# Input prefetch across the three phases through a shared x buffer, with the attention square scratch folded into the convolution accumulator and the lone-key activations moved

A Trainium2 kernel in raw Bass, reviewed for correctness before it was run.

## The reference

~~~python
import numpy as np
import jax
import jax.numpy as jnp
def _softmax(x, axis=-1):
    return jax.nn.softmax(x, axis=axis)
def _gelu(x):
    return jax.nn.gelu(x, approximate=True)
def _silu(x):
    return jax.nn.silu(x)
def _sigmoid(x):
    return jax.nn.sigmoid(x)
def _layernorm(x, axis=-1, eps=1e-05):
    m = jnp.mean(x, axis=axis, keepdims=True)
    v = jnp.var(x, axis=axis, keepdims=True)
    return (x - m) / jnp.sqrt(v + eps)
def _scatter_add(tgt, idx, src, axis=0):
    return tgt.at[idx].add(src)
def _segment_sum(src, seg, n):
    return jax.ops.segment_sum(src, seg, n)
kernel_name = 'mk_macaron_d1_jaxref_r4_be4fd2'
def setup_inputs(seed: int=0):
    np.random.seed(seed)
    _w = jnp.asarray
    def _L0_attn_setup():
        import jax, jax.numpy as jnp
        import numpy as np
        from jax.scipy.linalg import solve_triangular
        HID = 256
        H = 4
        D = HID // H
        P = H * D
        KW = 4
        C = 64
        EPS = 1e-05
        def _dwconv_silu(x, w):
            y = jax.lax.conv_general_dilated(x.transpose(0, 2, 1), w, window_strides=(1,), padding=[(KW - 1, 0)], feature_group_count=P, dimension_numbers=('NCH', 'OIH', 'NCH'))
            return jax.nn.silu(y).transpose(0, 2, 1)
        def _forward(x, Wq, Wk, Wv, Wb, conv_q_w, conv_k_w, conv_v_w, rms_w, Wo):
            B, L, _ = x.shape
            nc = L // C
            dt = x.dtype
            q = _dwconv_silu(x @ Wq, conv_q_w).reshape(B, L, H, D)
            k = _dwconv_silu(x @ Wk, conv_k_w).reshape(B, L, H, D)
            v = _dwconv_silu(x @ Wv, conv_v_w).reshape(B, L, H, D)
            q = q / jnp.linalg.norm(q, axis=-1, keepdims=True)
            k = k / jnp.linalg.norm(k, axis=-1, keepdims=True)
            beta = jax.nn.sigmoid(x @ Wb)
            def to_chunks(t):
                return t.transpose(0, 2, 1, 3).reshape(B, H, nc, C, D).transpose(2, 0, 1, 3, 4)
            Qc = to_chunks(q) * D ** (-0.5)
            Kc = to_chunks(k)
            Vc = to_chunks(v)
            Bc = beta.transpose(0, 2, 1).reshape(B, H, nc, C, 1).transpose(2, 0, 1, 3, 4)
            I32 = jnp.eye(C, dtype=jnp.float32)
            M = jnp.tril(jnp.ones((C, C), dt))
            def step(S, ch):
                Q, K, V, bt = ch
                Kb = K * bt
                Vb = V * bt
                A = jnp.eye(C, dtype=dt) + jnp.tril(jnp.einsum('bhcd,bhed->bhce', Kb, K), -1)
                T = solve_triangular(A.astype(jnp.float32), jnp.broadcast_to(I32, A.shape), lower=True).astype(dt)
                W = T @ Kb
                U = T @ Vb
                St = S.swapaxes(-1, -2)
                mid = U - W @ St
                O = Q @ St + jnp.einsum('bhcd,bhed->bhce', Q, K) * M @ mid
                S_new = S + mid.swapaxes(-1, -2) @ K
                return (S_new, O)
            S0 = jnp.zeros((B, H, D, D), dt)
            S, Os = jax.lax.scan(step, S0, (Qc, Kc, Vc, Bc))
            o = Os.transpose(1, 0, 3, 2, 4).reshape(B, L, H, D)
            o = o * jax.lax.rsqrt(jnp.mean(o * o, axis=-1, keepdims=True) + EPS) * rms_w
            o = o.reshape(B, L, P) @ Wo
            return (o, S)
        def _reference_tuple_inner(x, Wq, Wk, Wv, Wb, conv_q_w, conv_k_w, conv_v_w, rms_w, Wo):
            return _forward(x, Wq, Wk, Wv, Wb, conv_q_w, conv_k_w, conv_v_w, rms_w, Wo)
        key = jax.random.key(seed)
        ks = jax.random.split(key, 10)
        B, L = (4, 1024)
        f32 = jnp.float32
        return {'x': jax.random.normal(ks[0], (B, L, HID), f32), 'Wq': jax.random.normal(ks[1], (HID, P), f32) * 0.02, 'Wk': jax.random.normal(ks[2], (HID, P), f32) * 0.02, 'Wv': jax.random.normal(ks[3], (HID, P), f32) * 0.02, 'Wb': jax.random.normal(ks[4], (HID, H), f32) * 0.02, 'conv_q_w': jax.random.normal(ks[5], (P, 1, KW), f32) * 0.2, 'conv_k_w': jax.random.normal(ks[6], (P, 1, KW), f32) * 0.2, 'conv_v_w': jax.random.normal(ks[7], (P, 1, KW), f32) * 0.2, 'rms_w': jnp.ones((D,), f32), 'Wo': jax.random.normal(ks[8], (P, HID), f32) * 0.02}
    _L0_attn_in = _L0_attn_setup()
    def _L0_ffn_setup():
        import jax, jax.numpy as jnp
        import numpy as np
        TOP_K = 2
        key = jax.random.key(seed)
        k_x, k_g, k_w1, k_w2, k_w3 = jax.random.split(key, 5)
        B, S, D, H, E = (2, 128, 256, 128, 8)
        x = jax.random.normal(k_x, (B, S, D), dtype=jnp.float32)
        gate_w = jax.random.normal(k_g, (D, E), dtype=jnp.float32) * D ** (-0.5)
        w1 = jax.random.normal(k_w1, (E, D, H), dtype=jnp.float32) * 0.02
        w2 = jax.random.normal(k_w2, (E, H, D), dtype=jnp.float32) * 0.02
        w3 = jax.random.normal(k_w3, (E, D, H), dtype=jnp.float32) * 0.02
        return {'x': x, 'gate_w': gate_w, 'w1': w1, 'w2': w2, 'w3': w3}
    _L0_ffn_in = _L0_ffn_setup()
    _d = {'L0_attn_x': _L0_attn_in['x'], 'L0_attn_Wq': _L0_attn_in['Wq'], 'L0_attn_Wk': _L0_attn_in['Wk'], 'L0_attn_Wv': _L0_attn_in['Wv'], 'L0_attn_Wb': _L0_attn_in['Wb'], 'L0_attn_conv_q_w': _L0_attn_in['conv_q_w'], 'L0_attn_conv_k_w': _L0_attn_in['conv_k_w'], 'L0_attn_conv_v_w': _L0_attn_in['conv_v_w'], 'L0_attn_rms_w': _L0_attn_in['rms_w'], 'L0_attn_Wo': _L0_attn_in['Wo'], 'L0_ffn_gate_w': _L0_ffn_in['gate_w'], 'L0_ffn_w1': _L0_ffn_in['w1'], 'L0_ffn_w2': _L0_ffn_in['w2'], 'L0_ffn_w3': _L0_ffn_in['w3']}
    _x0 = _d['L0_attn_x']
    _d['L0_attn_x'] = jax.random.normal(jax.random.fold_in(jax.random.key(seed), 1), (2, 4096, 256), dtype=_x0.dtype)
    del _x0
    return _d
def reference(L0_attn_x, L0_attn_Wq, L0_attn_Wk, L0_attn_Wv, L0_attn_Wb, L0_attn_conv_q_w, L0_attn_conv_k_w, L0_attn_conv_v_w, L0_attn_rms_w, L0_attn_Wo, L0_ffn_gate_w, L0_ffn_w1, L0_ffn_w2, L0_ffn_w3):
    def _L0_attn_ref(x, Wq, Wk, Wv, Wb, conv_q_w, conv_k_w, conv_v_w, rms_w, Wo):
        import jax, jax.numpy as jnp
        import numpy as np
        from jax.scipy.linalg import solve_triangular
        HID = 256
        H = 4
        D = HID // H
        P = H * D
        KW = 4
        C = 64
        EPS = 1e-05
        def _dwconv_silu(x, w):
            y = jax.lax.conv_general_dilated(x.transpose(0, 2, 1), w, window_strides=(1,), padding=[(KW - 1, 0)], feature_group_count=P, dimension_numbers=('NCH', 'OIH', 'NCH'))
            return jax.nn.silu(y).transpose(0, 2, 1)
        def _forward(x, Wq, Wk, Wv, Wb, conv_q_w, conv_k_w, conv_v_w, rms_w, Wo):
            B, L, _ = x.shape
            nc = L // C
            dt = x.dtype
            q = _dwconv_silu(x @ Wq, conv_q_w).reshape(B, L, H, D)
            k = _dwconv_silu(x @ Wk, conv_k_w).reshape(B, L, H, D)
            v = _dwconv_silu(x @ Wv, conv_v_w).reshape(B, L, H, D)
            q = q / jnp.linalg.norm(q, axis=-1, keepdims=True)
            k = k / jnp.linalg.norm(k, axis=-1, keepdims=True)
            beta = jax.nn.sigmoid(x @ Wb)
            def to_chunks(t):
                return t.transpose(0, 2, 1, 3).reshape(B, H, nc, C, D).transpose(2, 0, 1, 3, 4)
            Qc = to_chunks(q) * D ** (-0.5)
            Kc = to_chunks(k)
            Vc = to_chunks(v)
            Bc = beta.transpose(0, 2, 1).reshape(B, H, nc, C, 1).transpose(2, 0, 1, 3, 4)
            I32 = jnp.eye(C, dtype=jnp.float32)
            M = jnp.tril(jnp.ones((C, C), dt))
            def step(S, ch):
                Q, K, V, bt = ch
                Kb = K * bt
                Vb = V * bt
                A = jnp.eye(C, dtype=dt) + jnp.tril(jnp.einsum('bhcd,bhed->bhce', Kb, K), -1)
                T = solve_triangular(A.astype(jnp.float32), jnp.broadcast_to(I32, A.shape), lower=True).astype(dt)
                W = T @ Kb
                U = T @ Vb
                St = S.swapaxes(-1, -2)
                mid = U - W @ St
                O = Q @ St + jnp.einsum('bhcd,bhed->bhce', Q, K) * M @ mid
                S_new = S + mid.swapaxes(-1, -2) @ K
                return (S_new, O)
            S0 = jnp.zeros((B, H, D, D), dt)
            S, Os = jax.lax.scan(step, S0, (Qc, Kc, Vc, Bc))
            o = Os.transpose(1, 0, 3, 2, 4).reshape(B, L, H, D)
            o = o * jax.lax.rsqrt(jnp.mean(o * o, axis=-1, keepdims=True) + EPS) * rms_w
            o = o.reshape(B, L, P) @ Wo
            return (o, S)
        def _reference_tuple_inner(x, Wq, Wk, Wv, Wb, conv_q_w, conv_k_w, conv_v_w, rms_w, Wo):
            return _forward(x, Wq, Wk, Wv, Wb, conv_q_w, conv_k_w, conv_v_w, rms_w, Wo)
        return _reference_tuple_inner(x, Wq, Wk, Wv, Wb, conv_q_w, conv_k_w, conv_v_w, rms_w, Wo)[0]
    def _L0_ffn_ref(x, gate_w, w1, w2, w3):
        import jax, jax.numpy as jnp
        import numpy as np
        TOP_K = 2
        B, S, D = x.shape
        E = gate_w.shape[1]
        xf = x.reshape(B * S, D)
        T = B * S
        logits = xf @ gate_w
        scores = jax.nn.softmax(logits, axis=-1)
        top_scores, top_idx = jax.lax.top_k(scores, TOP_K)
        scale = jnp.zeros((T, E), dtype=x.dtype).at[jnp.arange(T)[:, None], top_idx].set(top_scores)
        xs = scale.T[:, :, None] * xf[None, :, :]
        h = jax.nn.silu(jnp.einsum('etd,edh->eth', xs, w1)) * jnp.einsum('etd,edh->eth', xs, w3)
        y = jnp.einsum('eth,ehd->etd', h, w2)
        out = y.sum(axis=0)
        return out.reshape(B, S, D)
    x = L0_attn_x
    x = x + 0.5 * _L0_ffn_ref(_layernorm(x, axis=-1), L0_ffn_gate_w, L0_ffn_w1, L0_ffn_w2, L0_ffn_w3)
    x = x + _L0_attn_ref(_layernorm(x, axis=-1), L0_attn_Wq, L0_attn_Wk, L0_attn_Wv, L0_attn_Wb, L0_attn_conv_q_w, L0_attn_conv_k_w, L0_attn_conv_v_w, L0_attn_rms_w, L0_attn_Wo)
    x = x + 0.5 * _L0_ffn_ref(_layernorm(x, axis=-1), L0_ffn_gate_w, L0_ffn_w1, L0_ffn_w2, L0_ffn_w3)
    return x
_drawn_inputs = setup_inputs
def setup_inputs(seed=0):
    import zlib
    import numpy as np
    out = dict(_drawn_inputs(seed))
    spreads = {'L0_attn_rms_w': (1.0, 0.2)}
    factors = {'L0_ffn_gate_w': 8.0, 'L0_ffn_w1': 8.0, 'L0_ffn_w2': 8.0, 'L0_ffn_w3': 8.0}
    for name, (base, spread) in spreads.items():
        noise = np.random.default_rng([zlib.crc32(name.encode()), seed]).standard_normal(out[name].shape)
        drawn = base * np.exp(spread * noise) if base else spread * noise
        out[name] = jnp.asarray(drawn.astype(out[name].dtype))
    for name, factor in factors.items():
        out[name] = (out[name] * factor).astype(out[name].dtype)
    return out
~~~

## The kernel before

This version passed the check below.

Parts that the change does not touch are left out, as marked.

~~~python
from contextlib import ExitStack
from types import SimpleNamespace
import concourse.bass as bass
from concourse import mybir
P = 128
B, L, DM = 2, 4096, 256
NT = B * L // P
KC = DM // P
E, HF = 8, 128
TPB = 4
TB = TPB * P
H, D, KW = 4, 64, 4
PR = H // 2
NB = NT // TPB
EPS = 1e-5
F32 = mybir.dt.float32
F32R = mybir.dt.float32r
ALU = mybir.AluOpType
ACT = mybir.ActivationFunctionType
AX = mybir.AxisListType
def wait(eng, sem, value):
    if not (isinstance(value, int) and value <= 0):
# ... lines 23 to 29 left out
        body(i, 0, None)
        body(i, 1, None)
    body(count // 2 - 1, 0, count - 2)
    body(count // 2 - 1, 1, count - 1)
def allocate_weights(ctx, nc):
    def sb(n, shape, dt=F32):
        return ctx.enter_context(nc.sbuf_tensor(n, shape, dt))
    return SimpleNamespace(
        w1s=sb("w1s", [P, 2, KC, E, HF], F32R), w3s=sb("w3s", [P, 2, KC, E, HF], F32R),
        w2s=sb("w2s", [P, 2, E, DM], F32R), gws=sb("gws", [P, KC, 2, E], F32R),
        wqkv=sb("wqkv", [P, 2, KC, 3, DM], F32R), wbs=sb("wbs", [P, 2, KC, H], F32R),
        wos=sb("wos", [P, 2, PR, DM], F32R), taps=sb("taps", [P, 3, PR, KW]),
        ident=sb("ident", [P, P]))
def ffn(nc, name, src, dst, s_dram, kept, fresh=None):
    ctx = ExitStack()
    with ctx:
        def sb(n, shape, dt=F32):
            return ctx.enter_context(nc.sbuf_tensor(f"{name}_{n}", shape, dt))
        def sem(n):
            return ctx.enter_context(nc.semaphore(f"{name}_{n}"))
        w1s, w3s, w2s, gws, ident = kept.w1s, kept.w3s, kept.w2s, kept.gws, kept.ident
        if fresh:
            stage = sb("stage", [P, 2, E * DM])
            gstage = sb("gstage", [P, KC, E])
            astage = stage[:, 1].rearrange("p (j c d) -> p j c d", j=4, c=KC)
            bstage = sb("bstage", [P, KC, H])
            rms2 = sb("rms2", [P, 1])
        mhalf = sb("mhalf", [P, TPB])
        xin = sb("xin", [P, 2, TPB, DM])
        stats = sb("stats", [P, TPB, 6])
        mv = sb("mv", [P, TPB, 2])
        var_eps = sb("var_eps", [P, TPB])
        rstd = sb("rstd", [P, TPB])
        xn = sb("xn", [P, TPB, DM])
        xhi = sb("xhi", [P, 2, KC, TB], F32R)
        xlo = sb("xlo", [P, 2, KC, TB], F32R)
        lgT = sb("lgT", [2 * E, TB])
        lg = sb("lg", [P, TPB, E])
        lmax = sb("lmax", [P, TPB])
        lsub = sb("lsub", [P, TPB, E])
        lexp = sb("lexp", [P, TPB, E])
# ... lines 71 to 82 left out
        hlo = sb("hlo", [P, 4, TB], F32R)
        xres = sb("xres", [P, TPB, DM])
        def pt(n, shape):
            return ctx.enter_context(nc.psum_tensor(f"{name}_{n}", shape, F32))
        up = pt("up", [P, 2, 2, TB])
        yb = pt("yb", [P, TPB, DM])
        tr = pt("tr", [P, KC, TB])
        if fresh:
# ... lines 91 to 126 left out
        CH = 7
# ... lines 128 to 140 left out
        def _(sp):
            def load_x(m, i, c):
                wait(sp, xn_ready, m - 1)
                sp.dma_start(xin[:, c % 2], x_v[m]).then_inc(x_loaded[c % 2], 16)
            def load_res(n):
                wait(sp, stored, 16 * n)
# ... lines 147 to 158 left out
                      .then_inc(scB_loaded[h], 16)
            def load_attention_weights():
                sp.wait_ge(w_lo, 3)
                for j, w in enumerate((fresh.wk, fresh.wv, fresh.wq, fresh.wo)):
                    sp.dma_start(astage[:, j], w.rearrange("(c p) n -> p c n", p=P)).then_inc(attn_loaded, 16)
                sp.dma_start(bstage[:], fresh.wb.rearrange("(c p) n -> p c n", p=P)).then_inc(attn_loaded, 16)
                for j, w in enumerate((fresh.ck, fresh.cv, fresh.cq)):
                    sp.dma_start(kept.taps[:, j], w.rearrange("(r p) o k -> p r (o k)", p=P)).then_inc(attn_loaded, 16)
                for h in range(2):
                    sp.dma_start(rms2[h * D:(h + 1) * D, :], fresh.rms_w.rearrange("(d o) -> d o", o=1))\
                      .then_inc(attn_loaded, 16)
            if fresh:
                sp.dma_start(gstage[:], fresh.gate_w.rearrange("(c p) e -> p c e", p=P)).then_inc(s_w[0], 16)
            load_x(0, 0, 0)
            load_x(1, 0, 1)
            for k, (w, _) in enumerate(sets):
                if k == 2:
                    sp.wait_ge(w_lo, 2)
                o = stage[:, k % 2].rearrange("p (c e h) -> p c e h", c=KC, e=E) if k < 2 else \
                    stage[:, 0].rearrange("p (e d) -> p e d", e=E)
                if k < 2:
                    for q in range(KC):
                        sp.dma_start(o[:, q], w[:, q]).then_inc(s_w[1], 16)
                        sp.wait_ge(s_w[1], 16 * (2 * k + q + 1))
                else:
                    sp.dma_start(o, w).then_inc(s_w[1], 16)
            load_res(0)
            spread(0, 0)
            def body(i, c, n):
                n = 2 * i + c if n is None else n
                if not (isinstance(n, int) and n == 0):
                    store(n - 1)
                    load_res(n)
                if not (isinstance(n, int) and n + 2 >= NB):
                    load_x(n + 2, i, c + 2)
                if not (isinstance(n, int) and n + 1 >= NB):
                    spread(n + 1, c + 1)
                if fresh and isinstance(n, int) and n == 0:
                    load_attention_weights()
            blocks_of(sp, body, NB)
            store(NB - 1)
            sp.wait_ge(stored, 16 * NB)
        @block.tensor
        def _(pe):
            TERMS = [(0, 0), (0, 1), (1, 0)]
            def transposes(m):
                pe.wait_ge(xn_ready, m + 1)
                wait(pe, scT_copied, m)
                for j in range(TPB):
                    for q in range(KC):
                        last = pe.transpose(tr[:, q, j * P:(j + 1) * P], xn[:, j, q * P:(q + 1) * P], ident[:])
                last.then_inc(xT_done, 1)
            def logits(m, c):
# ... lines 212 to 218 left out
            def logits_back(m):
                pe.wait_ge(lgT_copied, m + 1)
                pass_by(pe, passed)
                for j in range(TPB):
                    last = pe.transpose(tr[:, 1, 2 * j * E:2 * (j + 1) * E], lgT[:, j * P:(j + 1) * P],
                                        ident[0:2 * E, 0:2 * E])
                last.then_inc(lg_done, 1)
            def scales_up(m):
                pe.wait_ge(scale_ready, m + 1)
                for j in range(TPB):
                    last = pe.transpose(tr[0:E, 0, j * P:(j + 1) * P], scale[:, j, :], ident[:])
                last.then_inc(scT_done, 1)
            def expert_up(n, c, k):
# ... lines 232 to 266 left out
            for k in range(2):
                expert_up(0, 0, k)
            if not fresh:
                scales_up(0)
            def body(i, c, n):
                n = 2 * i + c if n is None else n
                first, last = isinstance(n, int) and n == 0, isinstance(n, int) and n + 1 >= NB
                for k in range(E):
                    if k == 3 and not last:
                        logits_back(n + 1)
                    if not (first and k < 2):
                        expert_up(n, c, k)
                    if k >= 2:
                        expert_down(n, k - 2)
                    elif not first:
                        expert_down(n - 1, E + k - 2)
                    if not last:
                        if k == 0:
                            transposes(n + 1)
                        if k == 1:
                            logits(n + 1, c + 1)
                        if k == 5:
                            scales_up(n + 1)
            blocks_of(pe, body, NB)
            expert_down(NB - 1, E - 2)
            expert_down(NB - 1, E - 1)
        @block.vector
        def _(dve):
            def ln_stats(m, c, i):
                dve.wait_ge(x_loaded[c % 2], 16 * (i + c // 2 + 1))
                wait(dve, rstd_ready, m)
                wait(dve, xn_ready, m)
                for j in range(TPB):
                    dve.bn_stats(stats[:, j, :], xin[:, c % 2, j, :]).then_inc(stats_part, 1)
                dve.wait_ge(stats_part, TPB * (m + 1))
                pass_by(dve, passed)
                for j in range(TPB):
                    last = dve.bn_aggr(mv[:, j, :], stats[:, j, :])
                last.then_inc(stats_ready, 1)
            def normalize(m, c):
                dve.wait_ge(rstd_ready, m + 1)
                wait(dve, xT_done, m)
                for j in range(TPB):
                    last = dve.tensor_scalar(xn[:, j, :], xin[:, c % 2, j, :], mv[:, j, 0:1], rstd[:, j:j + 1],
                                             ALU.subtract, ALU.mult)
                last.then_inc(xn_ready, 1)
            def low_part(m, c):
                dve.wait_ge(xhi_ready, m + 1)
# ... lines 315 to 320 left out
            def minus_max(m):
                dve.wait_ge(lg_done, m + 1)
                parts = tr[:, 1, 0:2 * TPB * E].rearrange("p (j a e) -> p j a e", a=2, e=E)
                dve.tensor_reduce(lg[:], parts.rearrange("p j a e -> p j e a"), AX.X, ALU.add).then_inc(lg_ready, 1)
                dve.wait_ge(lg_ready, m + 1)
                dve.tensor_reduce(lmax[:], lg[:], AX.X, ALU.max).then_inc(chain, 1)
                dve.wait_ge(chain, CH * m + 1)
                wait(dve, lexp_ready, m)
                dve.tensor_tensor(lsub[:], lg[:], lmax[:].unsqueeze(2).broadcast_to([P, TPB, E]), ALU.subtract)\
                   .then_inc(lsub_ready, 1)
            def top_two(m):
                dve.wait_ge(lexp_ready, m + 1)
                dve.tensor_reduce(lsum[:], lexp[:], AX.X, ALU.add).then_inc(chain, 1)
                dve.wait_ge(chain, CH * m + 2)
                dve.reciprocal(linv[:], lsum[:]).then_inc(chain, 1)
# ... lines 336 to 371 left out
            def residual(n):
                dve.wait_ge(down_done, E * (n + 1))
                dve.wait_ge(res_loaded, 16 * (n + 1))
                dve.scalar_tensor_tensor(xres[:], yb[:], 0.5, xres[:], ALU.mult, ALU.add).then_inc(y_read, 1)
            def split_weights(k):
                if not fresh:
# ... lines 378 to 438 left out
        def _(act):
# ... lines 440 to 446 left out
            def silu(n, k):
                g = E * n + k
                act.wait_ge(ts_ready, g + 1)
                wait(act, hid_ready, g - 1)
                act.activation(sil[:, k % 2], ts[:, k % 2, 0], ACT.Silu).then_inc(sil_ready, 1)
            def high_hidden(n, k):
                g = E * n + k
# ... lines 454 to 495 left out
        def _(pool):
            pool.memset(mhalf[:], -0.5).then_inc(rstd_part, 1)
            if fresh:
                pool.memset(ident[:], 0.0).then_inc(id_set, 1)
                pool.wait_ge(id_set, 1)
                pool.affine_select(out=ident[:], in_=ident[:], compare_op=ALU.not_equal, fill=1.0, base=0,
                                   pattern=[[-1, P]], channel_multiplier=1).then_inc(id_set, 1)
            def inverse_std(m):
                pool.wait_ge(stats_ready, m + 1)
                wait(pool, xn_ready, m)
                pass_by(pool, passed)
                pool.tensor_scalar(var_eps[:], mv[:, :, 1], EPS, None, ALU.add).then_inc(rstd_part, 1)
                pool.wait_ge(rstd_part, m + 2)
                pool.tensor_tensor(rstd[:], var_eps[:], mhalf[:], ALU.pow).then_inc(rstd_ready, 1)
# ... lines 510 to 517 left out
            def body(i, c, n):
# ... lines 519 to 522 left out
                for k in range(1, E):
                    low_hidden(n, k - 1)
                    if k == 6 and not (isinstance(n, int) and n + 2 >= NB):
                        inverse_std(n + 2)
            blocks_of(pool, body, NB)
            low_hidden(NB - 1, E - 1)
def attention(nc, name, src, dst, n_dram, t_dram, kept):
    ctx = ExitStack()
    NS = L // P
    SB = 16
    NBK = P // SB
    BP = NBK * 2 * H
    PRODUCTS = [(16, "X"), (16, "U"), (16, "T"), (32, "X"), (32, "U"), (32, "T"), (64, "X"), (64, "U")]
    NP = len(PRODUCTS)
    NQ = 10
    T0 = NQ - NP
    with ctx:
        def sb(n, shape, dt=F32):
            return ctx.enter_context(nc.sbuf_tensor(f"{name}_{n}", shape, dt))
        def sem(n):
            return ctx.enter_context(nc.semaphore(f"{name}_{n}"))
        def sems(n, k):
            return [sem(f"{n}{j}") for j in range(k)]
        wqkv, wbs, wos, taps, ident = kept.wqkv, kept.wbs, kept.wos, kept.taps, kept.ident
        below = sb("below", [P, P])
        upto = sb("upto", [P, P])
        quarter = sb("quarter", [P, P])
        eye = sb("eye", [BP, SB, SB])
        powers = sb("powers", [P, 2, 2 * H])
        xin = sb("xin", [P, 2, 2, DM])
        stats = sb("stats", [P, 2, 6])
        mv = sb("mv", [P, 2, 2])
        var_eps = sb("var_eps", [P, 2])
        rstd = sb("rstd", [P, 2])
        xn = sb("xn", [P, 2, DM])
        xhi = sb("xhi", [P, KC, 2 * P], F32R)
        xlo = sb("xlo", [P, KC, 2 * P], F32R)
        raw = sb("raw", [P, 3, PR, 2, KW - 1 + P])
        acc = sb("acc", [P, 3, PR, 2, P])
        bth = sb("bth", [H, 2 * P])
        beta = sb("beta", [P, 2, H])
        kq = sb("kq", [P, 4, PR, 2, 2, P])
        kx = sb("kx", [P, PR, 2, 2, P])
        vch = sb("vch", [P, PR, 2, P])
        sq = sb("sq", [P, 2, 2, DM])
        ss = sb("ss", [P, 4, 2, 2, H])
        kn = sb("kn", [P, 2, H])
        rk = sb("rk", [P, 2, H])
        cc = sb("cc", [P, 4, 2, H])
        ktok = sb("ktok", [P, 4, 2, DM])
        vtok = sb("vtok", [P, 2 * DM])
        vn = sb("vn", [P, 4, 2, DM])
        nn = sb("nn", [P, 2, 2, H, P])
        at = sb("at", [P, 4, 2, H, P])
        small = sb("small", [BP, SB, SB])
        term = sb("term", [BP, SB, SB])
        inv = sb("inv", [BP, 2, SB, SB])
# ... lines 580 to 585 left out
        tc = sb("tc", [P, 2, H, P])
        state = sb("state", [P, 2, PR, P])
        mid = sb("mid", [P, 2, H, P])
        oms = sb("oms", [P, 2, H])
# ... lines 590 to 592 left out
        og = sb("og", [P, 2, H])
        on = sb("on", [P, 2, DM])
        othi = sb("othi", [P, PR, 2, P], F32R)
        otlo = sb("otlo", [P, PR, 2, P], F32R)
        xres = sb("xres", [P, 2, DM])
        def pt(n, shape):
            return ctx.enter_context(nc.psum_tensor(f"{name}_{n}", shape, F32))
# ... lines 600 to 627 left out
        TERMS = [(0, 0), (0, 1), (1, 0)]
        SOLVE = 2 * SB - 2
# ... lines 630 to 646 left out
        def _(sp):
            def hold(sem, value):
                wait(sp, sem, value)
                pass_by(sp, passed)
            def load_x(f):
                m, par, _ = f
                hold(xn_ready, m - 1)
                sp.dma_start(xin[:, par % 2], x_v[m]).then_inc(x_loaded[par % 2], 16)
            def spread_blocks(g):
                m, par, _ = g
                for s in range(2):
                    hold(gram_read[s], PR * (m + 1))
                for b in range(NBK):
                    a = slice(b * SB, (b + 1) * SB)
                    sp.dma_start(n_dram[b].rearrange("g r c -> r g c"),
                                 nn[a, par % 2].rearrange("p s h t -> p (s h) t")[:, :, a]).then_inc(blocks_out, 16)
            def take_blocks(g):
                m = g[0]
                hold(blocks_out, 16 * NBK * (m + 1))
                hold(solve_step, SOLVE * m)
                sp.dma_start(small[:], n_dram.rearrange("b g r c -> (b g) r c")).then_inc(blocks_in, 16)
            def collect_inverses(g):
                m = g[0]
                hold(solve_step, SOLVE * (m + 1))
                hold(tb_ready, 16 * NBK * m)
                for u in range(2):
                    sp.dma_start(t_dram[:, u].rearrange("b g r c -> b g (r c)"), inv[:, u].rearrange("p r c -> p (r c)"))\
                      .then_inc(inv_out, 16)
                for s in range(2):
                    hold(prod_read[s], NP * (m - 1) + 2)
                hold(inv_out, 32 * (m + 1))
                for b in range(NBK):
                    a = slice(b * SB, (b + 1) * SB)
                    sp.dma_start(tb[a].rearrange("p u s h t -> p (u s h) t")[:, :, a],
                                 t_dram[b].rearrange("u g r c -> r (u g) c")).then_inc(tb_ready, 16)
            def body(f, g, t, s):
                if g:
                    spread_blocks(g)
                if f and not (isinstance(f[0], int) and f[0] + 1 >= NS):
                    load_x(after(f))
                if s:
                    m = s[0]
                    hold(stored, 16 * m)
                    sp.dma_start(xres[:], x_v[m]).then_inc(res_loaded, 16)
                if g:
                    take_blocks(g)
                if s:
                    hold(y_read, m + 1)
                    sp.dma_start(o_v[m], xres[:]).then_inc(stored, 16)
                if g:
                    collect_inverses(g)
            load_x((0, 0, 0))
            steps_of(sp, body)
            hold(stored, 16 * NS)
        @block.tensor
        def _(pe):
            def x_turn(f):
                m = f[0]
                pe.wait_ge(xn_ready, m + 1)
                wait(pe, vtok_ready, m)
                for q in range(KC):
                    for s in range(2):
                        last = pe.transpose(fr[:, 0, (2 * q + s) * P:(2 * q + s + 1) * P],
                                            xn[:, s, q * P:(q + 1) * P], ident[:])
                last.then_inc(xT_done, 1)
            def project(out, w, col, start):
# ... lines 713 to 717 left out
            def qkv(f, j):
                m = f[0]
                if j == 0:
                    pe.wait_ge(xhi_ready, m + 1)
                    pe.wait_ge(xlo_ready, m + 1)
                    wait(pe, sq_ready, m)
                    wait(pe, ktok_ready, m)
                if j == 2:
                    pe.wait_ge(bth_ready, m + 1)
                for r in range(PR):
                    last = project(fr[:, (2, 0, 1)[j], r * 2 * P:(r + 1) * 2 * P],
                                   wqkv[:, :, :, j, :], slice(r * P, (r + 1) * P), r == 0)
                last.then_inc(qkv_done, 1)
            def beta_rows(f):
                m = f[0]
                project(fr[0:H, 1, 0:2 * P], wbs, slice(0, H), True).then_inc(beta_done, 1)
            def beta_turn(f):
                m = f[0]
# ... lines 736 to 756 left out
            def gram(g, q):
                m, par, _ = g
                if q == 0:
                    pe.wait_ge(kx_ready, 2 * (m + 1))
                for s in range(2):
                    wait(pe, gram_read[s], PR * m + q)
                    if q == 0:
                        wait(pe, prod_read[s], NP * (m - 1))
                    for h in range(2):
                        last = pe.matmul(tp[:, s, h * 2 * P:(h + 1) * 2 * P], kx[:, q, s, h, :],
                                         kq[:, par, q, s], start=(h == 0), stop=True, skip_group_check=True)
                    last.then_inc(gram_done[s], 1)
            def product(t, q):
                m, par, _ = t
# ... lines 771 to 773 left out
                for s in range(2):
# ... lines 775 to 777 left out
                    if q == 0:
                        pe.wait_ge(gram_read[s], min(PR * (m + 2), PR * NS) if isinstance(m, int) else PR * (m + 2))
                    for h in range(H):
                        n, half = nn[:, par % 2, s, h, :], slice(P // 2, P)
# ... lines 782 to 894 left out
                        if q == 1:
                            qkv(f, 0)
                            beta_rows(f)
                        if q == 4:
                            qkv(f, 2)
                        if q == 6:
                            beta_turn(f)
            steps_of(pe, body)
        @block.vector
        def _(dve):
            def norm_stats(f):
                m, par, turn = f
                dve.wait_ge(x_loaded[par % 2], 16 * (turn + 1))
                wait(dve, xn_ready, m)
                for s in range(2):
                    dve.bn_stats(stats[:, s, :], xin[:, par % 2, s, :]).then_inc(stats_part, 1)
                dve.wait_ge(stats_part, 2 * (m + 1))
                pass_by(dve, passed)
                for s in range(2):
                    last = dve.bn_aggr(mv[:, s, :], stats[:, s, :])
                last.then_inc(stats_ready, 1)
            def norm_in(f):
                m, par, turn = f
                dve.wait_ge(rstd_ready, m + 1)
                wait(dve, xT_done, m)
                for s in range(2):
                    last = dve.tensor_scalar(xn[:, s, :], xin[:, par % 2, s, :], mv[:, s, 0:1], rstd[:, s:s + 1],
                                             ALU.subtract, ALU.mult)
                last.then_inc(xn_ready, 1)
            def x_low(f):
                m = f[0]
                dve.wait_ge(xhi_ready, m + 1)
                dve.tensor_tensor(xlo[:].rearrange("p c t -> p (c t)"), fr[:, 0, :],
                                  xhi[:].rearrange("p c t -> p (c t)").bitcast(F32), ALU.subtract).then_inc(xlo_ready, 1)
            def history(f):
# ... lines 930 to 933 left out
            def conv(f, j, *at_taps):
                m = f[0]
                for tap in at_taps:
                    for r in range(PR):
                        n = 6 * j + 2 * (tap - 1) + r
                        if tap == 1:
                            dve.wait_ge(tap0_ready, 6 * m + 2 * j + r + 1)
                        else:
                            dve.wait_ge(conv_step, 18 * m + n - 1)
                        dve.scalar_tensor_tensor(acc[:, j, r], raw[:, j, r, :, tap:tap + P],
                                                 taps[:, j, r, tap:tap + 1], acc[:, j, r], ALU.mult, ALU.add)\
                           .then_inc(conv_step, 1)
            def betas(f):
                m = f[0]
                dve.wait_ge(bT_done, m + 1)
                wait(dve, cc_ready, m)
                dve.tensor_scalar(beta[:].rearrange("p s h -> p (s h)"), fr[:, 0, 0:2 * H], 0.5, 0.5, ALU.mult,
                                  ALU.add).then_inc(beta_ready, 1)
            def norms(f):
                m, par, _ = f
                dve.wait_ge(sq_ready, m + 1)
                wait(dve, og_ready, m - 3)
                wait(dve, cc_ready, m)
                dve.tensor_reduce(ss[:, par].rearrange("p s j h -> p (s j h)"),
                                  sq[:].rearrange("p s j (h d) -> p (s j h) d", d=D), AX.X, ALU.add).then_inc(ss_ready, 1)
                dve.wait_ge(ss_ready, m + 1)
                dve.reciprocal(rk[:], ss[:, par, :, 0, :]).then_inc(rk_ready, 1)
                dve.wait_ge(rk_ready, m + 1)
                dve.wait_ge(beta_ready, m + 1)
                dve.tensor_tensor(cc[:, par], beta[:], rk[:], ALU.mult).then_inc(cc_ready, 1)
            def gram_out(g, q):
                m, par, _ = g
                for s in range(2):
                    dve.wait_ge(gram_done[s], PR * m + q + 1)
                    if q == 0:
                        dve.wait_ge(cc_ready, m + 1)
                    v = tp[:, s, :].rearrange("p (h j t) -> p h j t", h=2, j=2)
# ... lines 971 to 977 left out
            def product_out(t, q):
                m, par, _ = t
                edge, kind = PRODUCTS[q]
                for s in range(2):
# ... lines 982 to 984 left out
                    if (edge, kind) == (64, "U"):
                        dve.wait_ge(tc_part, 2 * m + s + 1)
                        dve.wait_ge(prod_done[s], NP * m + q + 1)
                        half = slice(0, P // 2)
                        dve.scalar_tensor_tensor(tc[half, s, :, P // 2:],
                                                 tp[half, s, 0:2 * P].rearrange("p (h t) -> p h t", h=H), -1.0,
# ... lines 991 to 1022 left out
            def out_norm(st):
# ... lines 1024 to 1026 left out
                dve.tensor_reduce(oms[:].rearrange("p s h -> p (s h)"),
                                  on[:].rearrange("p s (h d) -> p (s h) d", d=D), AX.X, ALU.add).then_inc(oms_ready, 1)
            def out_scale(st):
                m = st[0]
# ... lines 1031 to 1042 left out
            def residual(st):
# ... lines 1044 to 1046 left out
                dve.tensor_tensor(xres[:].rearrange("p s d -> p (s d)"), ob[:], xres[:].rearrange("p s d -> p (s d)"),
                                  ALU.add).then_inc(y_read, 1)
            norm_stats((0, 0, 0))
            norm_in((0, 0, 0))
# ... lines 1051 to 1103 left out
        def _(act):
            def x_high(f):
                m = f[0]
                act.wait_ge(xT_done, m + 1)
                wait(act, qkv_done, 3 * m)
                act.activation(xhi[:].rearrange("p c t -> p (c t)"), fr[:, 0, :], ACT.Copy).then_inc(xhi_ready, 1)
            def raw_out(f, j):
                m = f[0]
                act.wait_ge(qkv_done, 3 * m + j + 1)
                act.wait_ge(hist_ready, m + 1)
                act.activation(raw[:, j].rearrange("p r s t -> p (r s) t")[:, :, KW - 1:],
                               fr[:, (2, 0, 1)[j], :].rearrange("p (g t) -> p g t", t=P), ACT.Copy).then_inc(raw_ready, 1)
            def tap0(f, j):
                m = f[0]
                act.wait_ge(raw_ready, 3 * m + j + 1)
                wait(act, silu_ready, 3 * m)
                wait(act, kx_ready, 2 * m)
                for r in range(PR):
                    act.activation(acc[:, j, r], raw[:, j, r, :, 0:P], ACT.Copy, scale=taps[:, j, r, 0:1])\
                       .then_inc(tap0_ready, 1)
            def beta_tanh(f):
                m = f[0]
                act.wait_ge(beta_done, m + 1)
                wait(act, bT_done, m)
                act.activation(bth[:], fr[0:H, 1, 0:2 * P], ACT.Tanh, scale=0.5).then_inc(bth_ready, 1)
            def silus(f, j):
                m, par, _ = f
                act.wait_ge(conv_step, 18 * m + 6 * (j + 1))
                if j == 0:
                    wait(act, o_done, m - 3)
                    wait(act, turned, 2 * m)
                out = (kq[:, par, :, :, 0, :], vch[:], kq[:, par, :, :, 1, :])[j]
                act.activation(out, acc[:, j], ACT.Silu).then_inc(silu_ready, 1)
                if j == 0:
                    for s in range(2):
                        wait(act, gram_done[s], PR * m)
                    for h in range(2):
                        a = slice(h * D, (h + 1) * D)
                        act.activation(kx[a, :, :, h, :], acc[a, 0], ACT.Silu).then_inc(kx_ready, 1)
            def squares(f):
                m, par, _ = f
                act.wait_ge(turned, 2 * m + 1)
                wait(act, ss_ready, m)
                act.activation(sq[:].rearrange("p s j d -> p s (j d)"), fr[:, 1:3, :], ACT.Square).then_inc(sq_ready, 1)
                wait(act, ds_done[1], m - 3)
                act.activation(ktok[:, par], fr[:, 1:3, 0:DM], ACT.Copy).then_inc(ktok_ready, 1)
                act.wait_ge(turned, 2 * (m + 1))
                wait(act, vn_ready, m)
                act.activation(vtok[:], fr[:, 0, :], ACT.Copy).then_inc(vtok_ready, 1)
            def product_out(t, q):
                m = t[0]
                edge, kind = PRODUCTS[q]
                w = P // 4
                for s in range(2):
                    act.wait_ge(prod_done[s], NP * m + q + 1)
                    if edge == 16:
                        last = act.activation(tt[:, s].rearrange("p h t -> p (h t)"), tp[:, s, :], ACT.Copy)
                    elif edge == 32 and kind != "T":
                        prod = tp[:, s, :].rearrange("p (h t) -> p h t", t=P)
                        for b in range(2):
                            rows, cols = slice(2 * b * w, (2 * b + 1) * w), slice((2 * b + 1) * w, (2 * b + 2) * w)
                            last = act.activation((x32 if kind == "X" else tu)[rows, s, :, cols], prod[rows, :, cols],
                                                  ACT.Copy, scale=(1.0 if kind == "X" else -1.0))
                    else:
                        half = tp[:, s, 0:2 * P].rearrange("p (h t) -> p h t", h=H)
                        if edge == 32:
                            last = act.activation(tt[0:2 * w, s, :, 0:2 * w], half[0:2 * w], ACT.Copy)
                        else:
                            last = act.activation(x64[0:2 * w, s], half[0:2 * w], ACT.Copy)
                    last.then_inc(prod_read[s], 1)
# ... lines 1174 to 1180 left out
            def out_squares(st):
                m = st[0]
                act.wait_ge(o_done, m + 1)
                wait(act, oT_done, m)
                act.activation(on[:].rearrange("p s d -> p (s d)"), ob[:], ACT.Square).then_inc(osq_ready, 1)
            def out_high(st):
                m = st[0]
# ... lines 1188 to 1191 left out
            def body(f, g, t, s):
                for q in range(NQ):
# ... lines 1194 to 1205 left out
                    if f:
# ... lines 1207 to 1210 left out
                        if q == 2:
                            raw_out(f, 1)
                            tap0(f, 1)
                        if q == 4:
                            raw_out(f, 2)
                            tap0(f, 2)
                        if q == 5:
                            silus(f, 0)
                        if q == 7:
                            silus(f, 1)
                        if q == 8:
                            silus(f, 2)
                        if q == 9:
                            squares(f)
            steps_of(act, body)
        @block.gpsimd
        def _(pool):
            count = [0]
            def link(ins):
                count[0] += 1
                ins.then_inc(mask_step, 1)
                pool.wait_ge(mask_step, count[0])
            def select(view, pattern, base, mult, op=ALU.is_ge, fill=0.0):
                link(pool.affine_select(out=view, in_=view, compare_op=op, fill=fill, base=base, pattern=pattern,
                                        channel_multiplier=mult))
            def inverse_std(m):
                pool.wait_ge(stats_ready, m + 1)
                wait(pool, xn_ready, m)
                pass_by(pool, passed)
                pool.tensor_scalar(var_eps[:], mv[:, :, 1], EPS, None, ALU.add).then_inc(rstd_part, 1)
                pool.wait_ge(rstd_part, m + 1)
                pool.tensor_tensor(rstd[:], var_eps[:], powers[:, 1, 0:2], ALU.pow).then_inc(rstd_ready, 1)
# ... lines 1243 to 1256 left out
            link(pool.affine_select(out=eye[:], in_=eye[:], compare_op=ALU.not_equal, fill=1.0, base=0,
                                    pattern=[[-1, SB], [1, SB]], channel_multiplier=0))
            pool.memset(kx[:], 0.0).then_inc(masks, 1)
            pool.wait_ge(masks, 1)
            def key_norms(f):
                m, par, _ = f
                pool.wait_ge(ss_ready, m + 1)
                wait(pool, vn_ready, m)
                pool.tensor_tensor(kn[:], ss[:, par, :, 0, :], powers[:, 0, :].rearrange("p (s h) -> p s h", s=2),
# ... lines 1266 to 1296 left out
            def out_factor(st):
# ... lines 1298 to 1303 left out
                pool.wait_ge(ovar_part, 2 * m + 2)
                pool.tensor_tensor(osum[:], ovar[:], oeps[:], ALU.add).then_inc(osum_ready, 1)
                pool.wait_ge(osum_ready, m + 1)
                wait(pool, on_ready, m)
# ... lines 1308 to 1322 left out
def build(nc, x, wq, wk, wv, wb, cq, ck, cv, rms_w, wo, gate_w, w1, w2, w3, out):
    def dram(n, shape):
        return nc.dram_tensor(n, shape, F32, kind="Internal").ap()
# ... lines 1326 to 1335 left out
_INS = ["L0_attn_x", "L0_attn_Wq", "L0_attn_Wk", "L0_attn_Wv", "L0_attn_Wb", "L0_attn_conv_q_w", "L0_attn_conv_k_w",
        "L0_attn_conv_v_w", "L0_attn_rms_w", "L0_attn_Wo", "L0_ffn_gate_w", "L0_ffn_w1", "L0_ffn_w2", "L0_ffn_w3"]
_OUTS = [((B, L, DM), "float32")]
def kernel(**inputs):
# ... lines 1340 to 1345 left out
    for name in _INS:
        a = _np.ascontiguousarray(inputs[name])
        arrays[f"in_{name}_dram"] = a
        args.append(nc.dram_tensor(f"in_{name}_dram", a.shape, _mybir.dt.from_np(a.dtype), kind="ExternalInput").ap())
    for i, (shape, dtype) in enumerate(_OUTS):
        dt = _mybir.dt.from_np(_np.dtype(dtype))
        args.append(nc.dram_tensor(f"out_{i}_dram", shape, dt, kind="ExternalOutput").ap())
# ... lines 1353 to 1356 left out
~~~

## The change

Each phase used to begin by loading its first two input blocks and waiting for them. The change keeps one x buffer, `xbuf`, alive across all phases, so the last turns of a phase load the next phase's first two blocks and signal `attn_x` or `ffn_x`. To pay for the larger buffer in attention, `sq` becomes a view of `acc`. The extra key copies move into `lone_keys`, after the three `silus`, so the key, value and query activations reach the tensor engine sooner.

~~~diff
--- before.py
+++ after.py
@@ -38,9 +38,12 @@
         w1s=sb("w1s", [P, 2, KC, E, HF], F32R), w3s=sb("w3s", [P, 2, KC, E, HF], F32R),
         w2s=sb("w2s", [P, 2, E, DM], F32R), gws=sb("gws", [P, KC, 2, E], F32R),
         wqkv=sb("wqkv", [P, 2, KC, 3, DM], F32R), wbs=sb("wbs", [P, 2, KC, H], F32R),
         wos=sb("wos", [P, 2, PR, DM], F32R), taps=sb("taps", [P, 3, PR, KW]),
-        ident=sb("ident", [P, P]))
+        ident=sb("ident", [P, P]),
+        xbuf=sb("xbuf", [P, 2, TPB, DM]),
+        attn_x=ctx.enter_context(nc.semaphore("attn_x_ahead")),
+        ffn_x=ctx.enter_context(nc.semaphore("ffn_x_ahead")))
 def ffn(nc, name, src, dst, s_dram, kept, fresh=None):
     ctx = ExitStack()
     with ctx:
         def sb(n, shape, dt=F32):
@@ -54,9 +57,9 @@
             astage = stage[:, 1].rearrange("p (j c d) -> p j c d", j=4, c=KC)
             bstage = sb("bstage", [P, KC, H])
             rms2 = sb("rms2", [P, 1])
         mhalf = sb("mhalf", [P, TPB])
-        xin = sb("xin", [P, 2, TPB, DM])
+        xin = kept.xbuf
         stats = sb("stats", [P, TPB, 6])
         mv = sb("mv", [P, TPB, 2])
         var_eps = sb("var_eps", [P, TPB])
         rstd = sb("rstd", [P, TPB])
@@ -167,11 +170,11 @@
                 for h in range(2):
                     sp.dma_start(rms2[h * D:(h + 1) * D, :], fresh.rms_w.rearrange("(d o) -> d o", o=1))\
                       .then_inc(attn_loaded, 16)
             if fresh:
+                load_x(0, 0, 0)
                 sp.dma_start(gstage[:], fresh.gate_w.rearrange("(c p) e -> p c e", p=P)).then_inc(s_w[0], 16)
-            load_x(0, 0, 0)
-            load_x(1, 0, 1)
+                load_x(1, 0, 1)
             for k, (w, _) in enumerate(sets):
                 if k == 2:
                     sp.wait_ge(w_lo, 2)
                 o = stage[:, k % 2].rearrange("p (c e h) -> p c e h", c=KC, e=E) if k < 2 else \
@@ -194,8 +197,13 @@
                 if not (isinstance(n, int) and n + 1 >= NB):
                     spread(n + 1, c + 1)
                 if fresh and isinstance(n, int) and n == 0:
                     load_attention_weights()
+                if fresh and isinstance(n, int) and n == NB - 1:
+                    sp.wait_ge(xn_ready, NB)
+                    steps = dst.rearrange("(s n p) d -> n p s d", s=2, p=P)
+                    for m in range(2):
+                        sp.dma_start(xin[:, m, 0:2], steps[m]).then_inc(kept.attn_x, 16)
             blocks_of(sp, body, NB)
             store(NB - 1)
             sp.wait_ge(stored, 16 * NB)
         @block.tensor
@@ -292,9 +300,14 @@
             expert_down(NB - 1, E - 1)
         @block.vector
         def _(dve):
             def ln_stats(m, c, i):
-                dve.wait_ge(x_loaded[c % 2], 16 * (i + c // 2 + 1))
+                if fresh:
+                    dve.wait_ge(x_loaded[c % 2], 16 * (i + c // 2 + 1))
+                elif isinstance(m, int) and m < 2:
+                    dve.wait_ge(kept.ffn_x, 16 * (m + 1))
+                else:
+                    dve.wait_ge(x_loaded[c % 2], 16 * (i + c // 2))
                 wait(dve, rstd_ready, m)
                 wait(dve, xn_ready, m)
                 for j in range(TPB):
                     dve.bn_stats(stats[:, j, :], xin[:, c % 2, j, :]).then_inc(stats_part, 1)
@@ -548,9 +561,9 @@
         upto = sb("upto", [P, P])
         quarter = sb("quarter", [P, P])
         eye = sb("eye", [BP, SB, SB])
         powers = sb("powers", [P, 2, 2 * H])
-        xin = sb("xin", [P, 2, 2, DM])
+        xin = kept.xbuf[:, :, 0:2]
         stats = sb("stats", [P, 2, 6])
         mv = sb("mv", [P, 2, 2])
         var_eps = sb("var_eps", [P, 2])
         rstd = sb("rstd", [P, 2])
@@ -558,14 +571,14 @@
         xhi = sb("xhi", [P, KC, 2 * P], F32R)
         xlo = sb("xlo", [P, KC, 2 * P], F32R)
         raw = sb("raw", [P, 3, PR, 2, KW - 1 + P])
         acc = sb("acc", [P, 3, PR, 2, P])
+        sq = acc[:].rearrange("p j r s t -> p (j r s t)")[:, 0:4 * DM].rearrange("p (s j d) -> p s j d", s=2, j=2)
         bth = sb("bth", [H, 2 * P])
         beta = sb("beta", [P, 2, H])
         kq = sb("kq", [P, 4, PR, 2, 2, P])
         kx = sb("kx", [P, PR, 2, 2, P])
         vch = sb("vch", [P, PR, 2, P])
-        sq = sb("sq", [P, 2, 2, DM])
         ss = sb("ss", [P, 4, 2, 2, H])
         kn = sb("kn", [P, 2, H])
         rk = sb("rk", [P, 2, H])
         cc = sb("cc", [P, 4, 2, H])
@@ -681,10 +694,15 @@
                                  t_dram[b].rearrange("u g r c -> r (u g) c")).then_inc(tb_ready, 16)
             def body(f, g, t, s):
                 if g:
                     spread_blocks(g)
-                if f and not (isinstance(f[0], int) and f[0] + 1 >= NS):
+                if f and not (isinstance(f[0], int) and f[0] + 1 in (1, NS)):
                     load_x(after(f))
+                if s and isinstance(s[0], int) and s[0] == NS - 2:
+                    hold(xn_ready, NS)
+                    for n in range(2):
+                        sp.dma_start(kept.xbuf[:, n], dst.rearrange("(n j p) d -> n p j d", j=TPB, p=P)[n])\
+                          .then_inc(kept.ffn_x, 16)
                 if s:
                     m = s[0]
                     hold(stored, 16 * m)
                     sp.dma_start(xres[:], x_v[m]).then_inc(res_loaded, 16)
@@ -694,9 +712,8 @@
                     hold(y_read, m + 1)
                     sp.dma_start(o_v[m], xres[:]).then_inc(stored, 16)
                 if g:
                     collect_inverses(g)
-            load_x((0, 0, 0))
             steps_of(sp, body)
             hold(stored, 16 * NS)
         @block.tensor
         def _(pe):
@@ -903,9 +920,12 @@
         @block.vector
         def _(dve):
             def norm_stats(f):
                 m, par, turn = f
-                dve.wait_ge(x_loaded[par % 2], 16 * (turn + 1))
+                if isinstance(m, int) and m < 2:
+                    dve.wait_ge(kept.attn_x, 16 * (m + 1))
+                else:
+                    dve.wait_ge(x_loaded[par % 2], 16 * turn)
                 wait(dve, xn_ready, m)
                 for s in range(2):
                     dve.bn_stats(stats[:, s, :], xin[:, par % 2, s, :]).then_inc(stats_part, 1)
                 dve.wait_ge(stats_part, 2 * (m + 1))
@@ -954,9 +974,9 @@
                 dve.wait_ge(sq_ready, m + 1)
                 wait(dve, og_ready, m - 3)
                 wait(dve, cc_ready, m)
                 dve.tensor_reduce(ss[:, par].rearrange("p s j h -> p (s j h)"),
-                                  sq[:].rearrange("p s j (h d) -> p (s j h) d", d=D), AX.X, ALU.add).then_inc(ss_ready, 1)
+                                  sq.rearrange("p s j (h d) -> p (s j h) d", d=D), AX.X, ALU.add).then_inc(ss_ready, 1)
                 dve.wait_ge(ss_ready, m + 1)
                 dve.reciprocal(rk[:], ss[:, par, :, 0, :]).then_inc(rk_ready, 1)
                 dve.wait_ge(rk_ready, m + 1)
                 dve.wait_ge(beta_ready, m + 1)
@@ -1117,8 +1137,9 @@
                 m = f[0]
                 act.wait_ge(raw_ready, 3 * m + j + 1)
                 wait(act, silu_ready, 3 * m)
                 wait(act, kx_ready, 2 * m)
+                wait(act, ss_ready, m)
                 for r in range(PR):
                     act.activation(acc[:, j, r], raw[:, j, r, :, 0:P], ACT.Copy, scale=taps[:, j, r, 0:1])\
                        .then_inc(tap0_ready, 1)
             def beta_tanh(f):
@@ -1133,19 +1154,20 @@
                     wait(act, o_done, m - 3)
                     wait(act, turned, 2 * m)
                 out = (kq[:, par, :, :, 0, :], vch[:], kq[:, par, :, :, 1, :])[j]
                 act.activation(out, acc[:, j], ACT.Silu).then_inc(silu_ready, 1)
-                if j == 0:
-                    for s in range(2):
-                        wait(act, gram_done[s], PR * m)
-                    for h in range(2):
-                        a = slice(h * D, (h + 1) * D)
-                        act.activation(kx[a, :, :, h, :], acc[a, 0], ACT.Silu).then_inc(kx_ready, 1)
+            def lone_keys(f):
+                m = f[0]
+                for s in range(2):
+                    wait(act, gram_done[s], PR * m)
+                for h in range(2):
+                    a = slice(h * D, (h + 1) * D)
+                    act.activation(kx[a, :, :, h, :], acc[a, 0], ACT.Silu).then_inc(kx_ready, 1)
             def squares(f):
                 m, par, _ = f
                 act.wait_ge(turned, 2 * m + 1)
                 wait(act, ss_ready, m)
-                act.activation(sq[:].rearrange("p s j d -> p s (j d)"), fr[:, 1:3, :], ACT.Square).then_inc(sq_ready, 1)
+                act.activation(sq.rearrange("p s j d -> p s (j d)"), fr[:, 1:3, :], ACT.Square).then_inc(sq_ready, 1)
                 wait(act, ds_done[1], m - 3)
                 act.activation(ktok[:, par], fr[:, 1:3, 0:DM], ACT.Copy).then_inc(ktok_ready, 1)
                 act.wait_ge(turned, 2 * (m + 1))
                 wait(act, vn_ready, m)
@@ -1219,8 +1241,9 @@
                         if q == 7:
                             silus(f, 1)
                         if q == 8:
                             silus(f, 2)
+                            lone_keys(f)
                         if q == 9:
                             squares(f)
             steps_of(act, body)
         @block.gpsimd
~~~

## The check

The check is the build for the chip, then a run in the instruction-level simulator with its race detector on. The run must end, and the outputs must be finite and agree with the reference within bounds. The ways it can end:

A. it passes
B. a data race: two accesses to the same memory (SBUF, PSUM or DRAM) that nothing orders, a PSUM bank conflict among them
C. a semaphore race: a wait that different increments can meet, or an increment or clear that is not ordered with a wait and can change what the wait sees
D. deadlock or hang: instructions wait on each other for ever, whether the build finds the cycle, the simulator stops, or the run times out
E. NaN or inf turns up in an output or on the way
F. wrong values: finite, but they differ from the reference by more than the check allows
G. a read of memory that was never written or still holds another tile's data, or an access out of bounds
H. the build refuses the kernel: no space, an operand or instruction that the hardware rules do not allow, or a check of the builder such as low-precision accumulation
I. the chip stops the program with an error

## The review, before the run

**Space and shapes.** `xbuf` is 2·4·256·4 = 8 KiB per partition. Each FFN loses its own 8 KiB `xin`. Attention loses a 4 KiB `xin` and a 4 KiB `sq`, so the totals do not change. `sq` needs 1024 floats and `acc` has 1536, so the view covers exactly `acc[:, 0]` and `acc[:, 1]`. The prefetch shapes match: [128, 2, 256] into `xin[:, m, 0:2]`, and [128, 4, 256] into `kept.xbuf[:, n]`.

**DRAM order of the prefetches.** At n = 15 `load_res(15)` has already waited for `stored` ≥ 240, so blocks 0 to 14 have landed. Attention steps 0 and 1 read rows 0–255 and 4096–4351, which lie in blocks 0 and 8. At s = 30 the earlier turn held `stored` ≥ 16·29, and rows 0–1023 come from steps 0 to 7. Both are safe.

**Overwriting `xbuf`.** `sp.wait_ge(xn_ready, NB)` and `hold(xn_ready, NS)` come after every read of the old contents. Neither wait depends on a later SP instruction. Safe.

**Counts on `x_loaded`.** In attention and in the second FFN, block 2 is now the first increment on `x_loaded[0]`. The waits become `16 * turn` and `16 * (i + c // 2)`, which give 16 for m = 2. `load_x(1)` is skipped at f = 0. Safe.

**`attn_x` and `ffn_x`.** Both prefetch loops issue two DMAs back to back on one semaphore, with no wait between them. The consumers are `dve.wait_ge(kept.attn_x, 16 * (m + 1))` and the same form on `ffn_x`.
- For m = 1 the value is 32, which needs both DMAs.
- For m = 0 the value is 16. In general, with two DMAs in flight on one semaphore, increments of the second can help meet such a value before the first has landed.
- The Trainium skill's DMA page says that completion is not FIFO per issuing engine, and that in-flight buffers need a semaphore each.
- The end of the phase waits only for `stored`. That orders the stores; neither prefetch semaphore is waited on there.

The older code avoids this form wherever it is visible. `x_loaded` is a pair of semaphores, `scB_loaded[h]` is another, and each weight load on `s_w[1]` is waited for before the next is issued. `blocks_out`, `inv_out` and `tb_ready` are waited on only at the total for a step. The m = 0 wait breaks that pattern in two phases, and it is the place that deserves the least trust.

**`sq` over `acc`.**
- The next `tap0` now waits `ss_ready` ≥ m, so `norms(m-1)` has finished reading. That `norms` belongs to the previous turn, so no cycle appears.
- `squares` waits `turned` ≥ 2m+1. The query transposes behind it need all three `silus`, which in turn need every convolution step.
- `lone_keys` is not covered. It reads `acc[a, 0]` after `silus(f, 2)`, and `squares` then writes the same bytes on the same engine. No visible wait on `kx_ready` sits between them, and `turned` does not appear to imply it.

In-order ScalarE execution probably protects the values. However, the code elsewhere waits for same-engine reuse, as in `wait(act, silu_ready, 3 * m)` and `wait(act, kx_ready, 2 * m)` in `tap0`. A strict detector could report a write-after-read here. This is the second doubt, and it comes later in the run than the first wait on `attn_x`.

**Numerics and uninitialised reads.** The arithmetic does not change. `lone_keys` still reads `acc[:, 0]` before `squares` replaces it in program order. `gram` still waits `kx_ready` ≥ 2(m+1). Every `xbuf` region that is read has been filled.

**Deadlock.** The prefetch conditions need integer indices in the last turns. `body(count // 2 - 1, 1, count - 1)` supplies one for the FFN. The attention drain turns presumably do too, since the last `f` was already tested as an integer.

Chances: A 0.27, B 0.23, C 0.41, D 0.03, E 0.01, F 0.02, G 0.01, H 0.02, I 0.00.

Forecast: C

## The result

The version failed with a data race.

~~~text
RaceCondition: Single-core race (core 0)
WRITE(attn_acc) without proper synchronization with prior op READ(attn_acc) which is Activation instruction #312, but this WRITE is only synchronized with Activation instructions through #311.
Prior Instruction I-8622 : ACT Activation out=[dt.float32@attn_kx_set:[[1024, 64], [256, 4], [1, 128]]] in=[dt.float32@attn_acc_set:[[1536, 64], [1, 512]], 0, 1, 0] func=ActivationFunctionType.Silu  update:S[attn_kx_ready]++1
Current Instruction I-8625 : ACT Activation wait:S[attn_turned]>=1 out=[dt.float32@attn_acc_set:[[1536, 128], [1, 1024]]] in=[dt.float32@attn_fr_set+512:[[1536, 128], [1, 1024]], 0, 1, 0] func=ActivationFunctionType.Square  update:S[attn_sq_ready]++1
~~~

## The repair

A later version passed the same check. Against the failing version:

~~~diff
--- before.py
+++ after.py
@@ -1159,19 +1159,19 @@
                 m = f[0]
                 for s in range(2):
                     wait(act, gram_done[s], PR * m)
                 for h in range(2):
                     a = slice(h * D, (h + 1) * D)
                     act.activation(kx[a, :, :, h, :], acc[a, 0], ACT.Silu).then_inc(kx_ready, 1)
             def squares(f):
                 m, par, _ = f
                 act.wait_ge(turned, 2 * m + 1)
-                wait(act, ss_ready, m)
+                act.wait_ge(kx_ready, 2 * (m + 1))
                 act.activation(sq.rearrange("p s j d -> p s (j d)"), fr[:, 1:3, :], ACT.Square).then_inc(sq_ready, 1)
                 wait(act, ds_done[1], m - 3)
                 act.activation(ktok[:, par], fr[:, 1:3, 0:DM], ACT.Copy).then_inc(ktok_ready, 1)
                 act.wait_ge(turned, 2 * (m + 1))
                 wait(act, vn_ready, m)
                 act.activation(vtok[:], fr[:, 0, :], ACT.Copy).then_inc(vtok_ready, 1)
             def product_out(t, q):
                 m = t[0]
                 edge, kind = PRODUCTS[q]
~~~

## Why

**The fault.** Two edits meet in it. The change makes `sq` a view of `acc`:

`sq = acc[:].rearrange("p j r s t -> p (j r s t)")[:, 0:4 * DM]`

That is 1024 of the 1536 floats in each partition's row, so it covers `acc[:, 0]` and `acc[:, 1]`. The change also moves the two extra key copies out of `silus(f, 0)` at q == 5 into `lone_keys(f)`, called after `silus(f, 2)` at q == 8. Those copies read `acc[a, 0]`, the first 512 floats of the row. At q == 9 `squares(f)` writes `sq` over the same bytes.

**What orders the two.** In the failing version `squares` waits on two things before the write.
- `act.wait_ge(turned, 2 * m + 1)` concerns work that follows the three `silus`. The copies do not signal that path; they signal `kx_ready`.
- `wait(act, ss_ready, m)` concerns `norms` of the turn before.

Neither wait covers the copies of this turn. The waits on `kx_ready` in `gram` and in the next `tap0` come too late or sit on another path.

**How the message comes about.** The Square waits for `S[attn_turned]>=1`. Since 2m + 1 = 1, this is m = 0. The prior read covers 64 partitions and 512 floats of `attn_acc`, with no offset printed, so it is the h = 0 copy. It updates `attn_kx_ready`. The write covers 128 partitions and 1024 floats of `attn_acc`. The tool counts the copy as Activation #312 and finds the write ordered only through #311. In the printed order, the activation just before the h = 0 copy is the third `silus`, so #311 fits `silus(f, 2)`. This is a write after a read on one engine, and the detector does not accept program order for it.

**Why the earlier version passed.** There `sq` was its own tensor. The next writer of `acc[:, 0]` after the copies was `tap0` of a later turn, which held `wait(act, kx_ready, 2 * m)`. The copies also came before the second and third `silus`. Had they stayed there, the prefix through the last `silus` would have included them, by the tool's own wording; that variant was not run.

**The repair.** `act.wait_ge(kx_ready, 2 * (m + 1))` in `squares` removes the race. Each turn adds two increments, so the value is met only when both copies of this turn have completed. The wait tests real completion, so it cures the missing order and does not merely silence the check. It cannot hang on the copies, because `lone_keys` comes earlier in the same instruction stream.

The removal of `wait(act, ss_ready, m)` has nothing to do with the race. The same condition now stands in `tap0`, which ScalarE passes earlier in the same turn, so the removed wait was redundant.

**What is not settled.** The repaired version still puts two DMAs on `attn_x` and two on `ffn_x` and waits for 16 at m = 0, and it passed. This check therefore did not object to that wait in this kernel. Passing does not prove it sound on a chip. The Trainium skill's page on DMA bandwidth and descriptors says that a later DMA's partial completions can help fill the count of an earlier one.

## On a chip

Nothing shown settles whether the values would go wrong on a chip. The Trainium skill's PSUM page calls the ScalarE queue strict FIFO, which makes a later write overtaking an earlier read unlikely, while its VectorE page measures missing same-engine order only for a read after a write. No wait in the failing code orders the two, and no chip run is shown.

## The review in hindsight

The review found the true cause and chose another letter. It wrote that `lone_keys` "is not covered", that `squares` "then writes the same bytes on the same engine", and that "No visible wait on `kx_ready` sits between them". That is the fault the tool reported, and it belongs to B.

The ranking rested on "In-order ScalarE execution probably protects the values" and on "it comes later in the run than the first wait on `attn_x`". Neither statement is shown false, but the first is about values, which a race detector does not judge, and the second settles the letter only if the detector rejects the m = 0 wait on a semaphore shared by two DMAs. That form is a hazard by the skill, and the older code avoids it where it is visible, but neither showed how this check treats it, and the repaired version passed with it unchanged.

For the race there was evidence nearer to the case, and the review quoted it: `tap0` spends `wait(act, silu_ready, 3 * m)` and `wait(act, kx_ready, 2 * m)` on reuse of `acc` by its own engine. Code that passed the check and pays for such waits suggests that program order alone does not satisfy the detector. A new writer of `acc` without the `kx_ready` wait deserved at least as much weight as the m = 0 wait.

## What to carry to other kernels

When a scratch tensor becomes a view of another, list every reader and writer of the shared bytes under either name and look, at each later access that conflicts, for a wait whose value is met only after the earlier access has completed. Repeat this for a read moved past the last instruction whose signal the writer's wait covers. This check refused a write after a read on ScalarE that program order alone ordered. Waits that the old code spends on its own engine are a sign of that.
